# A change to a kernel

A Trainium2 kernel in Tile for eight cores. Each change is traced through the code before it is run; then its result is given, and at the end why.

## The inputs

From the reference program:

~~~python
kernel_name = 'mk_vit_tower_d1_tok_img256_e98e00'
~~~

The reference program's inputs, by name, type and shape, before any split over the cores:

~~~text
x: bfloat16 [4, 64, 512, 64]
L0_tok_W: bfloat16 [256, 1152]
L0_attn_Wq: bfloat16 [256, 256]
L0_attn_bq: bfloat16 [256]
L0_attn_Wk: bfloat16 [256, 256]
L0_attn_bk: bfloat16 [256]
L0_attn_Wv: bfloat16 [256, 256]
L0_attn_bv: bfloat16 [256]
L0_attn_decay: bfloat16 [256]
L0_attn_ln1_g: bfloat16 [256]
L0_attn_ln1_b: bfloat16 [256]
L0_attn_W1: bfloat16 [1024, 256]
L0_attn_b1: bfloat16 [1024]
L0_attn_W2: bfloat16 [256, 1024]
L0_attn_b2: bfloat16 [256]
L0_attn_ln2_g: bfloat16 [256]
L0_attn_ln2_b: bfloat16 [256]
L0_ffn_router_w: bfloat16 [8, 256]
L0_ffn_w1: bfloat16 [8, 256, 256]
L0_ffn_b1: bfloat16 [8, 256]
L0_ffn_w2: bfloat16 [8, 256, 256]
L0_ffn_b2: bfloat16 [8, 256]
~~~

## The kernel

This version passes the check below. Parts that the changes do not touch are left out, as marked.

~~~python
import ml_dtypes
import numpy as np
import concourse.bass as bass
from concourse import mybir
from concourse.libnrt import PhysicalAddress
from concourse.replica_groups import get_dma_mask_from_physical, logical_to_physical_core_id
BF = mybir.dt.bfloat16
F32 = mybir.dt.float32
ACTF = mybir.ActivationFunctionType
ALU = mybir.AluOpType
ENG = mybir.EngineType
GROUPS = [list(range(8))]
EPS = 1e-5
NCH = 4
# ... lines 15 to 29 left out
def _route(arm, src, dst):
    base = arm.logical - arm.logical % 8
    node = arm.pa.node_id
    a = logical_to_physical_core_id(base + src, node)
    b = logical_to_physical_core_id(base + dst, node)
    pa = PhysicalAddress.from_phys(b)
    return dict(pid=pa.pnc, routing_id=pa.rid, dma_engine_mask=get_dma_mask_from_physical(a, b))
def _incs(arm, src, dst):
    return bin(_route(arm, src, dst)["dma_engine_mask"]).count("1")
class Sched:
    LAT = 150.0
    def __init__(self, tags):
# ... lines 42 to 48 stand in the diff
            self.tag_of[key] = tag
            w = list(w) + [key]
        preds = set()
        for key in r:
            preds.update(self.last_w.get(key, ()))
            if key in self.tag_of:
                self.users.setdefault(key, []).append(k)
            self.readers.setdefault(key, []).append(k)
        for key in w:
            preds.update(self.last_w.get(key, ()))
            preds.update(self.readers.get(key, ()))
            if key in self.tag_of:
                self.users.setdefault(key, []).append(k)
# ... lines 62 to 68 stand in the diff
        succ = [[] for _ in range(n)]
        for k, o in enumerate(ops):
            for p in o["preds"]:
                succ[p].append(k)
        prio = [0.0] * n
        for k in range(n - 1, -1, -1):
            o = ops[k]
            prio[k] = o["dur"] + o["post"] + max((prio[s] + self.LAT for s in succ[k]), default=0.0)
        npred = [len(o["preds"]) for o in ops]
        ready = [t0] * n
        avail = {k for k in range(n) if npred[k] == 0}
        free = dict(free0 or {})
        slots = {t: [t0] * b for t, b in self.tags.items()}
        left = {key: len(set(u)) for key, u in self.users.items()}
        rel = {key: 0.0 for key in left}
        uses = [set() for _ in range(n)]
        for key, u in self.users.items():
            for k in u:
                uses[k].add(key)
        out = []
        while avail:
            best = {}
# ... lines 91 to 110 stand in the diff
            for key in uses[k]:
                left[key] -= 1
                rel[key] = max(rel[key], f + o["post"] + self.LAT)
# ... lines 114 to 122 stand in the diff
                    avail.add(x)
# ... lines 124 to 131 stand in the diff
    out = outs[0]
    x = ins["x"]
    pe, act, dve, pool, sp = nc.tensor, nc.scalar, nc.vector, nc.gpsimd, nc.sync
    import contextlib
    with contextlib.ExitStack() as es:
        const = es.enter_context(tc.sbuf_pool(name="const", bufs=1))
        small = es.enter_context(tc.sbuf_pool(name="small", bufs=4))
        PS = {"mm": 2, "tr": 2, "tk": 2, "mo": 2}
# ... lines 140 to 145 left out
        def etile(shape, dt, name, **kw):
            return early.tile(shape, dt, name=name, **kw)
        def ctile(shape, dt, name):
            return const.tile(shape, dt, name=name)
        T = {}
        def ps(key, tag, shape, dt):
            T[key] = psp[tag].tile(shape, dt, name="p_" + tag, tag=tag)
            return T[key]
        tab = ctile([128, 192], BF, "tab")
        tab_d = nc.inline_tensor(_table(), name="own_tab")
        sp.dma_start(out=tab[:], in_=tab_d[:, :])
        ident = tab[:, 0:128]
        wtok = etile([128, 2, 1152], BF, "wtok")
        for a in range(2):
            (act, sp)[a].dma_start(out=wtok[:, a], in_=ins["L0_tok_W"][a * 128:(a + 1) * 128, :])
        xst = etile([128, 64, 4, 32], BF, "xst")
        xs = etile([128, 4, 4, 17, 32], BF, "xs")
        xv = x[0].rearrange("c (m h r) v -> h c m (r v)", h=2, r=4)
        vrow = etile([48, 128], BF, "vrow")
        vecs = [("decay", "L0_attn_decay", 2), ("g1", "L0_attn_ln1_g", 2), ("be1", "L0_attn_ln1_b", 2),
                ("bk", "L0_attn_bk", 2), ("bv", "L0_attn_bv", 2), ("bq", "L0_attn_bq", 2),
# ... lines 167 to 184 stand in the diff
                nm = ("Wk", "Wv", "Wq")[q]
                wnat[nm] = etile([128, 2, 256], BF, nm + "n")
                sp.dma_start(out=wnat[nm][:], in_=ins["L0_attn_" + nm].rearrange("(a p) k -> p a k", p=128))
        xe = ctile([128, 32], BF, "xe")
        for h in range(2):
            sp.dma_start(out=xe[h * 64:(h + 1) * 64], in_=x[0, :, 511, :])
        rwn = etile([8, 256], BF, "rwn")
        sp.dma_start(out=rwn[:], in_=ins["L0_ffn_router_w"][:, :])
        w1n = etile([128, 8, 256], BF, "w1n")
# ... lines 194 to 201 stand in the diff
        ew2 = ctile([128, 8, 2, 256], BF, "ew2")
        sp.dma_start(out=ew1[:], in_=ins["L0_ffn_w1"].rearrange("e (a p) k -> p e a k", p=128))
        sp.dma_start(out=ew2[:], in_=ins["L0_ffn_w2"].rearrange("e (a p) k -> p e a k", p=128))
        hq = ctile([128, NCH, 4, 256], BF, "hq")
        rho = ctile([128, NCH, 4], F32, "rho")
        su1 = ctile([128, NCH, 4], F32, "su1")
        mu0 = ctile([128, NCH, 4], F32, "mu0")
        qd = ctile([128, 2, 2048], BF, "qd")
        rl = ctile([128, 2, 2048], BF, "rl")
        cprev = ctile([128, 2, 32], F32, "cprev")
        w1T = ctile([128, 16, 128], BF, "w1T")
# ... lines 213 to 219 stand in the diff
        mem = etile([128, 2, NCH, 512], F32, "mem")
        wqkv = {nm: etile([128, 4, 128], BF, nm + "T") for nm in ("Wk", "Wv", "Wq")}
        dlo = etile([128, 2, 64], F32, "dlo")
        dhi = etile([128, 2, 33], F32, "dhi")
        dec = etile([128, 2, 512], F32, "dec")
        zrow = etile([128, 64], F32, "zrow")
        wp = etile([128, 2, 16, 64], BF, "wp")
        wT = etile([128, 8, 256], BF, "wT")
        kmat = etile([128, 64, 64], BF, "kmat")
# ... lines 229 to 232 left out
        def V(nm, i):
            return vec[:, vcol[nm] + i:vcol[nm] + i + 1]
        def chunk_of(t, m, j):
            return t[:, m, j * 512:(j + 1) * 512]
        def seg(t, m, j):
            return chunk_of(t, m, j).rearrange("p (v nl i) -> p i nl v", nl=4, i=4)
        def n4(ap):
            return ap.rearrange("p (i nl v) -> p i nl v", i=4, nl=4)
        S = Sched(dict(PS, kT=3, kv=3, vT=3))
# ... lines 242 to 258 stand in the diff
            dve.memset(cl[:, :, 0:1], 0.0)
        S.add("DVE", 500.0, c_misc, w=["misc"])
        def mk_kmat(lo, hi, e):
            idx = tab[:, 0:64]
            e.tensor_tensor(out=kmat[:, lo:hi], in0=tab[:, 128 + lo:128 + hi].unsqueeze(2).to_broadcast([128, hi - lo, 64]),
# ... lines 264 to 283 stand in the diff
            n = len(blocks)
            def f(name=name):
                pt = ps(name, "tr", [128, 4, 128], BF)
# ... lines 287 to 294 stand in the diff
                ch = c2 * 2 + k
                for a in range(2):
                    bl.append(wp[:, a, 2 * ch:2 * ch + 2].rearrange("p t c -> p (t c)"))
            tr4("wtr%d" % c2, wT[:, c2 * 2:c2 * 2 + 2].rearrange("p a b -> p (a b)"), bl, ["wp%d" % (c2 // 2)], "wT%d" % c2,
                ("ACT", "DVE")[c2 % 2])
        sA = {}
        for rp in range(2):
            for par in range(2):
                def f(rp=rp, par=par):
                    p = ps(("we", rp, par), "mm", [128, 2, 256], F32)
                    for k in range(2):
                        for c in range(4):
                            ch = par * 4 + c
# ... lines 308 to 314 stand in the diff
                act.copy(sA[rp][:], T["we", rp, 0][:])
            S.add("ACT", 478.0, g, r=[("we", rp, 0)], w=["sA%d" % rp])
            for s in range(2):
                S.add("DVE", 663.0, lambda rp=rp, s=s: (dve.tensor_add if s == 0 else dve.tensor_sub)(
                    weff[:, rp * 2:rp * 2 + 2, s], sA[rp][:], T["we", rp, 1][:]),
                    r=["sA%d" % rp, ("we", rp, 1)], w=["weff%d%d" % (rp, s)])
        WEFF = ["weff%d%d" % (a, b) for a in range(2) for b in range(2)]
# ... lines 322 to 328 stand in the diff
                dve.tensor_copy(dec[:, m], V("decay", m).to_broadcast([128, 512]))
                dve.memset(dec[:, m].rearrange("p (v n) -> p v n", n=16)[:, :, 0:1], 0.0)
        S.add("DVE", 1000.0, mk_dec, r=["vec"], w=["dec"])
        def mk_pow():
            for m in range(2):
                dve.tensor_tensor_scan(dlo[:, m], V("decay", m).to_broadcast([128, 64]), zrow[:], 1.0, op0=ALU.mult, op1=ALU.add)
            for m in range(2):
                dve.tensor_tensor_scan(dhi[:, m, 1:33], dlo[:, m, 63:64].to_broadcast([128, 32]), zrow[:, 0:32], 1.0,
                                       op0=ALU.mult, op1=ALU.add)
        S.add("DVE", 900.0, mk_pow, r=["vec", "misc"], w=["dpow"])
        for nm in ("Wk", "Wv", "Wq"):
            tr4(nm + "tr", wqkv[nm][:].rearrange("p a b -> p (a b)"),
                [wnat[nm][:, m, k * 128:(k + 1) * 128] for k in range(2) for m in range(2)], [nm], nm + "T",
# ... lines 342 to 350 stand in the diff
            st = ("st", j)
            def mkst(j=j):
                for nm, w in (("st", 24), ("mv", 8), ("uv", 8), ("rr", 8), ("nmu", 4)):
                    T[nm, j] = small.tile([128, w], F32, name=nm, tag=nm)
            for ip in range(2):
                key = ("ph", j, ip)
                need = [("xs", j, i) for i in range(4)] + ([("xs", j + 1, 0)] if ip else [])
                def f(j=j, ip=ip, key=key):
                    p = ps(key, ("tk", "mo")[ip], [128, 2, 256], F32)
                    for k in range(2):
                        n_mm = 0
                        for s in range(2):
                            i = ip * 2 + k + s
                            lo = 4 * j + (1 if i == 4 else 0)
# ... lines 365 to 379 left out
            def f(j=j):
                mv = T["mv", j][:].rearrange("p (i t) -> p i t", t=2)
                dve.tensor_scalar(T["uv", j][:, 0:4], mv[:, :, 1], 1.0 + EPS, EPS * EPS, op0=ALU.mult, op1=ALU.add)
                dve.tensor_scalar(T["uv", j][:, 4:8], mv[:, :, 1], EPS, None, op0=ALU.add)
            S.add("DVE", 142.0, f, r=[("mv", j, 0), ("mv", j, 1)], w=[("uv", j)])
            S.add("Pool", 1650.0, lambda j=j: pool.tensor_tensor(out=T["rr", j][:], in0=T["uv", j][:], in1=mhalf[:], op=ALU.pow),
                  r=[("uv", j), "misc"], w=[("rr", j)])
            S.add("DVE", 80.0, lambda j=j: dve.scalar_tensor_tensor(
# ... lines 388 to 396 stand in the diff
                dve.tensor_mul(rho[:, j], su1[:, j], T["rr", j][:, 4:8])
            S.add("DVE", 330.0, f, r=[("rr", j), ("mv", j, 0), ("nmu", j)], w=[("fx", j)])
            for m in range(2):
                key = ("ht", j, m)
                def f(j=j, m=m, key=key):
                    p = ps(key, "tr", [128, 4, 128], BF)
# ... lines 403 to 411 stand in the diff
                    for k in range(2):
                        pe.matmul(p[:], lhsT=wqkv[nm][:, k * 2 + m], rhs=(seg if nm == "Wq" else chunk_of)(hT, k, j),
                                  start=k == 0, stop=k == 1)
                S.add("PE", 535.0, f, r=[nm + "T", ("hT", j, 0), ("hT", j, 1)], alloc=[(key, "mm")] + list(extra))
# ... lines 416 to 425 stand in the diff
                    dve.scalar_tensor_tensor(T[kvk][:], T[vp][:], V("bv", m), T[kk][:], op0=ALU.add, op1=ALU.mult)
                vk = ("vT", j, m)
                def fa(vk=vk, vp=vp, m=m):
                    T[vk] = early.tile([128, 512], BF, name="vT", tag="vT", bufs=3)
                    act.activation(T[vk][:], T[vp][:], ACTF.Identity, bias=V("bv", m))
# ... lines 431 to 437 stand in the diff
                    S.add("Pool", 1000.0, fb, r=[vk, kk], w=[kvk])
                if j > 0:
                    def f(kvk=kvk, m=m, j=j):
                        first = T[kvk][:].rearrange("p (v n) -> p v n", n=16)[:, :, 0]
                        prev = mem[:, m, j - 1].rearrange("p (v n) -> p v n", n=16)[:, :, 15]
                        dve.scalar_tensor_tensor(first, prev, V("decay", m), first, op0=ALU.mult, op1=ALU.add)
                    S.add("DVE", 100.0, f, r=[("mem", j - 1, m), "vec"], w=[kvk])
                S.add("DVE", 1116.0, lambda kvk=kvk, m=m, j=j: dve.tensor_tensor_scan(
                    mem[:, m, j], dec[:, m], T[kvk][:], 0.0, op0=ALU.mult, op1=ALU.add),
                    r=["dec", kvk], w=[("mem", j, m)])
# ... lines 448 to 462 stand in the diff
                mem[:, m, 3].rearrange("p (v n) -> p v n", n=16)[:, :, 15], 0.0, op0=ALU.mult, op1=ALU.add),
                r=[("mem", 3, m), "dpow", "misc"], w=[("cl", m)])
        S.add("DVE", 70.0, lambda: dve.tensor_copy(csend[:], cl[:, :, 32]), r=[("cl", 0), ("cl", 1)], w=["csend"])
        def f():
            for arm in tc.SwitchCoreId([ENG.Pool], n=256):
                r = arm.logical % 8
                if r % 2 == 0:
                    oc.remote_dma(crecv[:], csend[:], remote_sem=oc.sems[NCH], **_route(arm, r, r + 1))
                else:
                    oc.wait_entry_barrier(synchronizes=[])
                    oc.wait_inc(oc.sems[NCH], _incs(arm, r - 1, r), acquire=[crecv[:]])
        S.add("COLL", 100.0, f, r=["csend", "misc"], w=["crecv"], post=4000.0)
        def f():
            for m in range(2):
                dve.scalar_tensor_tensor(cprev[:, m], dhi[:, m, 0:32], crecv[:, m:m + 1], cl[:, m, 0:32], op0=ALU.mult, op1=ALU.add)
        S.add("DVE", 200.0, f, r=["crecv", ("cl", 0), ("cl", 1), "dpow"], w=["cprev"])
        def qdc(j, m, e):
            o = chunk_of(qd, m, j).rearrange("p (a v) -> p a v", v=32)
            e.tensor_tensor(out=o, in0=o, in1=cprev[:, m].unsqueeze(1).to_broadcast([128, 16, 32]), op=ALU.mult)
# ... lines 482 to 488 left out
        def f():
            p = ps("prw", "tr", [128, 2, 8], BF)
            for k in range(2):
                pe.transpose(p[:, k], rwn[:, k * 128:(k + 1) * 128], tab[0:8, 0:8])
        S.add("PE", 100.0, f, r=["late"], alloc=("prw", "tr"))
        S.add("DVE", 80.0, lambda: dve.tensor_copy(rwT[:], T["prw"][:]), r=["prw"], w=["rwT"])
        dve.memset(crecv[:], 0.0)
        oc = es.enter_context(tc.collective(replica_groups=GROUPS, shared_outs=[crecv[:]] + [e[:] for e in every], sems=NCH + 1))
        order = tc.manual_schedule(engines={ENG.PE, ENG.Activation, ENG.DVE, ENG.Pool})
        order.__enter__()
        free = S.run()
        early_cm.__exit__(None, None, None)
        psum_cm.close()
# ... lines 502 to 508 stand in the diff
            T[key] = late.tile(shape, dt, name=key[0], tag=key[0], bufs=bufs or LT[key[0]])
            return T[key]
        def stats_op(key, mvk, src, rk, ip):
            def f():
                if ip == 0:
                    T[mvk] = small.tile([128, 4, 2], F32, name="bmv", tag="bmv")
                    T[mvk, "s"] = small.tile([128, 4, 6], F32, name="bst", tag="bst")
                for i in (2 * ip, 2 * ip + 1):
                    dve.bn_stats(T[mvk, "s"][:, i], src(i))
                for i in (2 * ip, 2 * ip + 1):
                    dve.bn_aggr(T[mvk][:, i], T[mvk, "s"][:, i])
            S.add("DVE", 850.0, f, r=rk, w=[(mvk, ip)])
        def rstd_ops(mvk, rkey):
            def f():
                T[rkey, "v"] = small.tile([128, 4], F32, name="bve", tag="bve")
                dve.tensor_scalar(T[rkey, "v"][:], T[mvk][:, :, 1], EPS, None, op0=ALU.add)
            S.add("DVE", 71.0, f, r=[(mvk, 0), (mvk, 1)], w=[(rkey, "v")])
            def f():
                T[rkey] = small.tile([128, 4], F32, name="brs", tag="brs")
                pool.tensor_tensor(out=T[rkey][:], in0=T[rkey, "v"][:], in1=mhalf[:, 0:4], op=ALU.pow)
            S.add("Pool", 983.0, f, r=[(rkey, "v")], w=[rkey])
        for j in range(NCH):
            K = lambda nm, j=j: (nm, j)
# ... lines 532 to 542 stand in the diff
                def f(j=j, ip=ip, key=key):
                    p = ps(key, "tk", [128, 2, 256], F32)
                    for k in range(2):
                        lo = j * 512 + (ip * 2 + k) * 128
                        for m in range(2):
                            o = p[:, k, m * 128:(m + 1) * 128]
                            pe.matmul(o, lhsT=rl[:, m, lo:lo + 128], rhs=ident, start=True, stop=False)
                            pe.matmul(o, lhsT=qd[:, m, lo:lo + 128], rhs=ident, start=False, stop=True)
                S.add("PE", 560.0, f, r=[("qd", j, 0), ("qd", j, 1), ("opx", j)][:2 + ip], w=[("opx", j)] if ip == 0 else [],
                      alloc=[(key, "tk")] + ([(K("xt"), "xt")] if ip == 0 else []))
                def f(j=j, ip=ip, key=key):
                    if ip == 0:
                        lt(("xt", j), [128, 4, 256], BF)
                    for k in range(2):
                        i = ip * 2 + k
                        dve.scalar_tensor_tensor(T["xt", j][:, i], hq[:, j, i], rho[:, j, i:i + 1], T[key][:, k],
                                                 op0=ALU.mult, op1=ALU.add)
                if ip == 0:
                    S.add("DVE", 800.0, f, r=[key], w=[("xt", j, 0), K("xt")])
                else:
                    S.add("DVE", 800.0, f, r=[key, ("xt", j, 0)], w=[("xt", j, 1)])
# ... lines 564 to 570 stand in the diff
                mv = T["mv2", j]
                for i in range(4):
                    dve.tensor_scalar(h2[:, i], T["xt", j][:, i], mv[:, i, 0:1], T["r2", j][:, i:i + 1],
                                      op0=ALU.subtract, op1=ALU.mult)
            S.add("DVE", 660.0, f, r=[("r2", j), K("xt"), (("mv2", j), 0), (("mv2", j), 1)], alloc=(K("h2"), "h2"))
            def feat(srck, dstk, j=j, g=None):
                for m in range(2):
                    key = (dstk, "p", j, m)
                    def f(m=m, key=key):
                        p = ps(key, "tr", [128, 4, 128], BF)
                        for i in range(4):
                            pe.transpose(p[:, i], T[srck, j][:, i, m * 128:(m + 1) * 128], ident)
# ... lines 583 to 597 left out
            for fb in range(8):
                key = ("m1", j, fb)
                def f(j=j, fb=fb, key=key):
                    p = ps(key, "mm", [128, 512], F32)
                    for k in range(2):
                        pe.matmul(p[:], lhsT=w1T[:, k * 8 + fb], rhs=T["h2T", j][:, k], start=k == 0, stop=k == 1)
                S.add("PE", 535.0, f, r=H2 + ([("om1", j)] if fb else []), w=[] if fb else [("om1", j)], alloc=[(key, "mm")] + ([(K("g1T"), "g1T")] if fb == 0 else []))
                def f(j=j, fb=fb, key=key):
                    if fb == 0:
                        lt(("g1T", j), [128, 8, 512], BF)
                    act.activation(T["g1T", j][:, fb], T[key][:], ACTF.Relu, bias=V("b1", fb))
                if fb == 0:
                    S.add("ACT", 571.0, f, r=[key], w=[("g1T", j, 0), K("g1T")])
                else:
                    S.add("ACT", 571.0, f, r=[key, ("g1T", j, 0)], w=[("g1T", j, fb)])
            for ip in range(2):
                key = ("m2", j, ip)
                for k2 in range(2):
                    def f(j=j, ip=ip, k2=k2, key=key):
                        if k2 == 0:
                            ps(key, "tk", [128, 2, 256], F32)
                        p = T[key]
# ... lines 620 to 632 stand in the diff
                    dve.tensor_add(T["h1", j][:, ip * 2:ip * 2 + 2], T[key][:], T["xx", j][:, ip * 2:ip * 2 + 2])
                if ip == 0:
                    S.add("DVE", 663.0, f, r=[key, K("xx")], w=[("h1", j, 0), K("h1")])
                else:
                    S.add("DVE", 663.0, f, r=[key, K("xx"), ("h1", j, 0)], w=[("h1", j, 1)])
                stats_op(None, ("mv3", j), lambda i, j=j: T["h1", j][:, i], [("h1", j, ip), K("h1")], ip)
            rstd_ops(("mv3", j), ("r3", j))
            def f(j=j):
                mt = lt(("mt", j), [128, 4, 256], BF)
                mv = T["mv3", j]
                for i in range(4):
                    dve.tensor_scalar(mt[:, i], T["h1", j][:, i], mv[:, i, 0:1], T["r3", j][:, i:i + 1],
                                      op0=ALU.subtract, op1=ALU.mult)
            S.add("DVE", 800.0, f, r=[("r3", j), K("h1"), ("h1", j, 0), ("h1", j, 1), (("mv3", j), 0), (("mv3", j), 1)],
                  alloc=(K("mt"), "mt"))
            def f(j=j):
                a = lt(("acc", j), [128, 4, 256], F32)
                pool.tensor_tensor(out=a[:], in0=T["h1", j][:], in1=T["mt", j][:], op=ALU.add)
# ... lines 651 to 653 left out
            def f(j=j):
                p = ps(("pl", j), "tr", [128, 4, 8], F32)
                for i in range(4):
                    for k in range(2):
                        pe.matmul(p[:, i], lhsT=T["mT", j][:, k, i * 128:(i + 1) * 128], rhs=rwT[:, k], start=k == 0, stop=k == 1)
            S.add("PE", 520.0, f, r=MT, alloc=(("pl", j), "tr"))
            def f(j=j):
                for nm in ("lg", "top", "ex", "th", "cw"):
                    T[nm] = small.tile([128, 4, 8], F32, name=nm, tag=nm)
# ... lines 663 to 671 left out
            def f(j=j):
                R = T["rt", j]
                lg, top, ex, th, cw = (R[k] for k in ("lg", "top", "ex", "th", "cw"))
                dve.tensor_tensor(out=cw[:], in0=lg[:], in1=top[:, :, 1:2].to_broadcast([128, 4, 8]), op=ALU.is_ge)
# ... lines 676 to 683 left out
                S1 = small.tile([128, 4], F32, name="S", tag="S")
# ... lines 685 to 693 left out
            def f(j=j):
                p = ps(("pcT", j), "tr", [8, 4, 128], BF)
                for i in range(4):
                    pe.transpose(p[:, i], T["rt", j]["cwb"][:, i], ident)
            S.add("PE", 280.0, f, r=[("cwb", j)], alloc=(("pcT", j), "tr"))
            def f(j=j):
                T["cT", j] = small.tile([8, 512], BF, name="cT", tag="cT")
                act.copy(T["cT", j][:], T["pcT", j][:].rearrange("p a b -> p (a b)"))
# ... lines 702 to 708 stand in the diff
            S.add("SP", 200.0, f, r=[("cT", j)], alloc=(K("cwB"), "cwB"), post=7500.0)
            for ip in range(2):
                def f(j=j, ip=ip):
                    p = ps(("mo", j, ip), "mo", [128, 2, 256], F32)
                    for k2 in range(2):
                        i = ip * 2 + k2
                        pe.matmul(p[:, k2], lhsT=T["cT", j][:, i * 128:(i + 1) * 128], rhs=eb2[:], start=k2 == 0, stop=False)
                S.add("PE", 270.0, f, r=[("cT", j)] + ([("omo", j)] if ip else []), w=["omoc"] + ([] if ip else [("omo", j)]), alloc=(("mo", j, ip), "mo"))
# ... lines 717 to 719 left out
                    def f(j=j, e=e, fb=fb, key=key):
                        p = ps(key, "mm", [128, 512], F32)
                        for k in range(2):
                            pe.matmul(p[:], lhsT=ew1[:, e, k, fb * 128:(fb + 1) * 128], rhs=T["mT", j][:, k], start=k == 0, stop=k == 1)
                    gk = ("gT", j, e)
                    S.add("PE", 535.0, f, r=MT + ([("oe", j, e)] if fb else []), w=[] if fb else [("oe", j, e), "oec"], alloc=[(key, "mm")] + ([(gk, "gT")] if fb == 0 else []))
                    def f(j=j, e=e, fb=fb, key=key, gk=gk):
                        if fb == 0:
                            lt(gk, [128, 2, 512], BF)
                        act.activation(T[gk][:, fb], T[key][:], ACTF.Gelu, bias=V("eb1", e * 2 + fb))
# ... lines 730 to 733 left out
                    S.add("DVE", 335.0, lambda j=j, e=e, fb=fb, gk=gk: dve.tensor_mul(
                        T[gk][:, fb], T[gk][:, fb], T["cwB", j][:, e]), r=[K("cwB"), gk], w=[(gk, fb)])
                for ip in range(2):
                    def f(j=j, e=e, ip=ip, gk=gk):
                        p = T["mo", j, ip]
                        for k2 in range(2):
                            i = ip * 2 + k2
                            for k in range(2):
                                pe.matmul(p[:, k2], lhsT=T[gk][:, k, i * 128:(i + 1) * 128], rhs=ew2[:, e, k],
                                          start=False, stop=e == 7 and k == 1 and k2 == 1)
                    S.add("PE", 540.0, f, r=[gk, (gk, 0), (gk, 1)], w=[("mo", j, ip)])
            for ip in range(2):
                def f(j=j, ip=ip):
                    if ip == 0:
                        lt(("ob", j), [128, 4, 256], BF)
                    dve.tensor_add(T["ob", j][:, 2 * ip:2 * ip + 2], T["mo", j, ip][:], T["acc", j][:, 2 * ip:2 * ip + 2])
# ... lines 750 to 753 left out
            def f(j=j):
                ob = T["ob", j][:].rearrange("p a b -> p (a b)")
                def dst(r):
                    return out[r // 2].rearrange("(hf v c nl i) d -> hf c nl v (i d)", hf=2, v=32, c=NCH, nl=4)[r % 2, j]
                sp.dma_start(out=dst(0), in_=ob)
                for arm in tc.SwitchCoreId([ENG.Pool, ENG.SP], n=256):
                    r = arm.logical % 8
                    if r:
                        oc.remote_dma(every[j][r - 1], ob, remote_sem=oc.sems[j], **_route(arm, r, 0))
# ... lines 763 to 768 left out
        S.run(t0=min(free["DVE"], free["PE"]), free0=free)
        order.__exit__(None, None, None)
~~~

## The check

Each version is built for the chip and then run in the instruction-level simulator with its race detector on. The run must end, and the outputs must be finite and agree with the reference within bounds. A version can fail by a data race, a semaphore race, a deadlock, NaN or inf, wrong values, a read of memory that it has not written, or a refusal by the build. The simulator fills memory that was never written with NaN and refuses most reads of bytes that still belong to an earlier tile. Tile gives a tile its slot at its first write; tiles of one tag take their slots in the order in which the code first writes them, while other ready work may be reordered; a deadlock over slots is found when the kernel is built. The race detector takes semaphore waits and drains, with what follows from them, as order. Queue order serves between TensorE's matmuls and transposes, except in the row-tile case below; on another engine it does not order a compute instruction's write after an earlier compute instruction's read, whatever the distance. It also counts as data races, when nothing orders them, two engines on one PSUM bank and 32-partition quadrant, reads included; two matmuls from different row tiles of one tiling mode into one bank and quadrant; and two Pool instructions in which different Q7 cores both read or both write the same 16 partitions, the cores being counted from each operand's start partition. A wait on an engine's compute instruction covers its earlier compute instructions. Most reads of SBUF or PSUM bytes last written under another tensor's name are refused, padding included.

## Change 1, to the kernel above

~~~diff
--- before.py
+++ after.py
@@ -42,7 +42,7 @@
         self.ops, self.last_w, self.readers, self.users, self.tag_of = [], {}, {}, {}, {}
         self.tags = tags
         self.bonus = 0.0
-    def add(self, eng, dur, emit, r=(), w=(), alloc=None, post=0.0):
+    def add(self, eng, dur=None, emit=None, r=(), w=(), alloc=None, post=0.0):
         k = len(self.ops)
         alloc = [] if alloc is None else [alloc] if not isinstance(alloc, list) else alloc
         for key, tag in alloc:
@@ -62,7 +62,8 @@
             self.last_w[key] = [k]
             self.readers[key] = []
         preds.discard(k)
-        self.ops.append(dict(eng=eng, dur=dur, emit=emit, preds=preds, alloc=alloc, post=post, bonus=self.bonus, w=list(w)))
+        alts = [(eng, dur, emit)] if isinstance(eng, str) else eng
+        self.ops.append(dict(alts=alts, dur=min(a[1] for a in alts), preds=preds, alloc=alloc, post=post, bonus=self.bonus))
     def run(self, t0=0.0, free0=None, win=120.0):
         ops = self.ops
         n = len(ops)
@@ -91,20 +92,20 @@
             starts = {}
             for k in avail:
                 o = ops[k]
-                s = max(free.get(o["eng"], t0), ready[k])
                 if any(not slots[t] for _, t in o["alloc"]):
                     continue
-                s = max([s] + [min(slots[t]) for _, t in o["alloc"]])
-                starts[k] = s
-                e = o["eng"]
-                best[e] = min(best.get(e, 1e18), s)
-            assert starts, ("no slot can become free", [(ops[k]["eng"], ops[k]["alloc"]) for k in avail], {t: [k for k in left if self.tag_of[k] == t and 0 < left[k] < len(set(self.users[k]))] for t in slots if not slots[t]})
+                s = max([ready[k]] + [min(slots[t]) for _, t in o["alloc"]])
+                alt = min(o["alts"], key=lambda a: max(s, free.get(a[0], t0)) + a[1])
+                s = max(s, free.get(alt[0], t0))
+                starts[k] = s, alt
+                best[alt[0]] = min(best.get(alt[0], 1e18), s)
+            assert starts, "no slot can become free"
             eng = min(best, key=lambda e: best[e])
-            cand = [k for k in starts if ops[k]["eng"] == eng and starts[k] <= best[eng] + win]
+            cand = [k for k in starts if starts[k][1][0] == eng and starts[k][0] <= best[eng] + win]
             k = max(cand, key=lambda k: (prio[k] + ops[k]["bonus"], -k))
             o = ops[k]
-            s = starts[k]
-            f = s + o["dur"]
+            s, alt = starts[k]
+            f = s + alt[1]
             free[eng] = f
             for _, t in o["alloc"]:
                 slots[t].remove(min(slots[t]))
@@ -114,9 +115,10 @@
                 if left[key] == 0:
                     slots[self.tag_of[key]].append(rel[key])
             avail.discard(k)
-            out.append((s, k))
+            out.append((s, k, alt))
             for x in succ[k]:
-                lat = (60.0 if eng != "PE" else 0.0) if ops[x]["eng"] == eng else self.LAT
+                same = all(a[0] == eng for a in ops[x]["alts"])
+                lat = (60.0 if eng != "PE" else 0.0) if same else self.LAT
                 ready[x] = max(ready[x], f + o["post"] + lat)
                 npred[x] -= 1
                 if npred[x] == 0:
@@ -124,8 +126,8 @@
         assert len(out) == n
         self.out = out
         out.sort(key=lambda a: (a[0], a[1]))
-        for _, k in out:
-            ops[k]["emit"]()
+        for _, _, alt in out:
+            alt[2]()
         return free
 def kernel(tc, ins, outs):
     nc = tc.nc
@@ -167,18 +169,19 @@
                 ("g2", "L0_attn_ln2_g", 2), ("be2", "L0_attn_ln2_b", 2), ("b1", "L0_attn_b1", 8),
                 ("eb1", "L0_ffn_b1", 16)]
         vcol = {}
+        vdma = []
         row = 0
         for nm, key, n in vecs:
             vcol[nm] = row
             src = ins[key]
             src = (src.rearrange("e f -> (e f)") if len(src.shape) == 2 else src).rearrange("(a p) -> a p", p=128)
-            pool.dma_start(out=vrow[row:row + n, :], in_=src)
+            vdma.append((row, n, src))
             row += n
         NV = row
         wnat = {}
         for q in range(4):
             for h in range(2):
-                (sp if h == 0 else act).dma_start(
+                sp.dma_start(
                     out=xst[h * 64:(h + 1) * 64, q * 16:(q + 1) * 16].rearrange("c m r v -> c m (r v)"),
                     in_=xv[h, :, q * 16:(q + 1) * 16])
             if q < 3:
@@ -194,8 +197,8 @@
         sp.dma_start(out=w1n[:], in_=ins["L0_attn_W1"].rearrange("(a p) k -> p a k", p=128))
         w2n = etile([128, 2, 1024], BF, "w2n")
         sp.dma_start(out=w2n[:], in_=ins["L0_attn_W2"].rearrange("(a p) k -> p a k", p=128))
-        b2row = ctile([1, 256], BF, "b2row")
-        sp.dma_start(out=b2row[:], in_=ins["L0_attn_b2"].rearrange("(o k) -> o k", o=1))
+        b2B = ctile([128, 256], BF, "b2B")
+        sp.dma_start(out=b2B[:], in_=ins["L0_attn_b2"].rearrange("(o k) -> o k", o=1).to_broadcast([128, 256]))
         eb2 = ctile([8, 256], BF, "eb2")
         sp.dma_start(out=eb2[:], in_=ins["L0_ffn_b2"][:, :])
         ew1 = ctile([128, 8, 2, 256], BF, "ew1")
@@ -213,7 +216,6 @@
         w2T = ctile([128, 16, 128], BF, "w2T")
         rwT = ctile([128, 2, 8], BF, "rwT")
         vec = ctile([128, 48], F32, "vec")
-        ones = ctile([1, 128], BF, "ones")
         mhalf = ctile([128, 8], F32, "mhalf")
         hT = etile([128, 2, 2048], BF, "hT")
         qP = etile([128, 2, 2048], BF, "qP")
@@ -242,17 +244,15 @@
         X_AT = {0: 17600.0, 1: 21000.0, 2: 24400.0, 3: 27500.0}
         def arrive(key, t):
             S.add("dma_" + key, t, lambda: None, w=[key])
-        arrive("tab", 2800.0)
+        arrive("tab", 2300.0)
         arrive("W", 4200.0)
-        arrive("vrow", 14000.0)
         for q in range(4):
-            arrive("x%d" % q, 7500.0 + 3400.0 * q)
+            arrive("x%d" % q, 7200.0 + 3300.0 * q)
         for i, nm in enumerate(("Wk", "Wv", "Wq")):
             arrive(nm, 9000.0 + 3400.0 * i)
         arrive("late", 20000.0)
         arrive("late2", 24000.0)
         def c_misc():
-            dve.memset(ones[:], 1.0)
             dve.memset(mhalf[:], -0.5)
             dve.memset(zrow[:], 0.0)
             dve.memset(dhi[:, :, 0:1], 1.0)
@@ -264,20 +264,38 @@
                             in1=fold[:].unsqueeze(1).to_broadcast([128, hi - lo, 64]), op=ALU.mult)
         fold = etile([128, 64], BF, "fold")
         S.add("DVE", 100.0, lambda: dve.tensor_add(fold[:], tab[:, 0:64], tab[:, 64:128]), r=["tab"], w=["fold"])
-        for g in range(4):
-            eng, e, d = ("DVE", dve, 1150.0) if g in (0, 2) else ("Pool", pool, 1900.0)
-            S.add(eng, d, lambda g=g, e=e: mk_kmat(g * 16, (g + 1) * 16, e), r=["tab", "fold"], w=["kmat%d" % g])
+        for g in range(8):
+            S.add([("DVE", 600.0, lambda g=g: mk_kmat(g * 8, (g + 1) * 8, dve)),
+                   ("Pool", 960.0, lambda g=g: mk_kmat(g * 8, (g + 1) * 8, pool))], r=["tab", "fold"], w=["kmat%d" % g])
+        for g in range(2):
+            def f(g=g):
+                for lo, n, src in vdma[5 * g:5 * g + 5]:
+                    pool.dma_start(out=vrow[lo:lo + n, :], in_=src)
+            S.add("Pool", 2600.0, f, r=["kmat%d" % q for q in range(8)], w=["vrow%d" % g], post=2200.0)
         wv = wtok[:].rearrange("p a (k c) -> p a k c", c=64)
-        def mk_wp(par):
+        def mk_wp(par, cp):
             for a in range(2):
                 if par == 0:
-                    dve.tensor_copy(wp[:, a, 0:5], wv[:, a, 0:9:2])
-                    dve.tensor_copy(wp[:, a, 5:8], wv[:, a, 11:16:2])
+                    cp(wp[:, a, 0:5], wv[:, a, 0:9:2])
+                    cp(wp[:, a, 5:8], wv[:, a, 11:16:2])
                 else:
-                    act.copy(wp[:, a, 8:12], wv[:, a, 1:8:2])
-                    act.copy(wp[:, a, 12:16], wv[:, a, 10:17:2])
-        S.add("DVE", 700.0, lambda: mk_wp(0), r=["W"], w=["wp0"])
-        S.add("ACT", 1700.0, lambda: mk_wp(1), r=["W"], w=["wp1"])
+                    cp(wp[:, a, 8:12], wv[:, a, 1:8:2])
+                    cp(wp[:, a, 12:16], wv[:, a, 10:17:2])
+        for par in range(2):
+            S.add([("DVE", 810.0, lambda par=par: mk_wp(par, dve.tensor_copy)), ("ACT", 1300.0, lambda par=par: mk_wp(par, act.copy))],
+                  r=["W"], w=["wp%d" % par])
+        warm = etile([128, 512], BF, "warm")
+        dve.memset(warm[:], 0.0)
+        def f():
+            p = ps("warm", "mm", [128, 512], F32)
+            for _ in range(9):
+                pe.matmul(p[:], lhsT=warm[:, 0:128], rhs=warm[:], start=True, stop=True)
+        S.add("PE", 3900.0, f, alloc=("warm", "mm"))
+        def bias_evac(eng, o, i, b):
+            if eng == "ACT":
+                act.activation(o, i, ACTF.Identity, bias=b)
+            else:
+                dve.tensor_scalar(o, i, b, None, op0=ALU.add)
         def evac(eng, o, i):
             (act.copy if eng == "ACT" else dve.tensor_copy)(o, i)
         def tr4(name, dst, blocks, rkeys, wkey, eng):
@@ -287,8 +305,8 @@
                 for k, b in enumerate(blocks):
                     pe.transpose(pt[:, k], b, ident)
             S.add("PE", 70.0 * n, f, r=rkeys + ["tab"], alloc=(name, "tr"))
-            S.add(eng, 478.0 if eng == "ACT" else 663.0, lambda: evac(eng, dst, T[name][:, 0:n].rearrange("p a b -> p (a b)")),
-                  r=[name], w=[wkey])
+            S.add([(e, d, lambda e=e: evac(e, dst, T[name][:, 0:n].rearrange("p a b -> p (a b)")))
+                   for e, d in (("ACT", 478.0), ("DVE", 331.0))], r=[name], w=[wkey])
         for c2 in range(4):
             bl = []
             for k in range(2):
@@ -308,7 +326,7 @@
                             r = rp * 2 + k
                             pe.matmul(p[:, k], lhsT=kmat[:, (ch * 4 + r) * 2:(ch * 4 + r) * 2 + 2].rearrange("p h c -> p (h c)"),
                                       rhs=wT[:, ch], start=c == 0, stop=c == 3)
-                S.add("PE", 1400.0, f, r=["wT%d" % (2 * par), "wT%d" % (2 * par + 1), "kmat%d" % (2 * par), "kmat%d" % (2 * par + 1)],
+                S.add("PE", 1400.0, f, r=["wT%d" % (2 * par), "wT%d" % (2 * par + 1)] + ["kmat%d" % (4 * par + q) for q in range(4)],
                       alloc=(("we", rp, par), "mm"))
             def g(rp=rp):
                 sA[rp] = etile([128, 2, 256], F32, "sA%d" % rp)
@@ -322,7 +340,7 @@
         def f():
             p = ps("vtr", "tr", [128, 48], BF)
             pe.transpose(p[:, 0:NV], vrow[0:NV, :], tab[0:NV, 0:NV])
-        S.add("PE", 70.0, f, r=["vrow", "tab"], alloc=("vtr", "tr"))
+        S.add("PE", 70.0, f, r=["vrow0", "vrow1", "tab"], alloc=("vtr", "tr"))
         S.add("DVE", 120.0, lambda: dve.tensor_copy(vec[:, 0:NV], T["vtr"][:, 0:NV]), r=["vtr"], w=["vec"])
         def mk_dec():
             for m in range(2):
@@ -342,9 +360,9 @@
                 "ACT" if nm == "Wv" else "DVE")
         for j in range(NCH):
             for i in range(4):
-                S.add(*(("DVE", 200.0) if j == 0 else ("Pool", 560.0)), lambda i=i, j=j: (dve if j == 0 else pool).tensor_copy(
-                    xs[:, :, i, 4 * j:4 * j + 4], xst[:, 16 * j + i:16 * j + i + 13:4].rearrange("p m r v -> p r m v")),
-                    r=["x%d" % j], w=[("xs", j, i)])
+                S.add([(nm, d, lambda i=i, j=j, e=e: e.tensor_copy(
+                    xs[:, :, i, 4 * j:4 * j + 4], xst[:, 16 * j + i:16 * j + i + 13:4].rearrange("p m r v -> p r m v")))
+                    for nm, e, d in (("DVE", dve, 202.0), ("Pool", pool, 550.0))], r=["x%d" % j], w=[("xs", j, i)])
         S.add("DVE", 150.0, lambda: dve.tensor_copy(xs[:, :, 0, 16], xe[:].unsqueeze(1).to_broadcast([128, 4, 32])),
               r=["late"], w=[("xs", 4, 0)])
         for j in range(NCH):
@@ -388,9 +406,12 @@
                 T["nmu", j][:], T["mv", j][:].rearrange("p (i t) -> p i t", t=2)[:, :, 0], -1.0, T["rr", j][:, 0:4],
                 op0=ALU.mult, op1=ALU.mult), r=[("rr", j), ("mv", j, 0)], w=[("nmu", j)])
             for i in range(4):
-                S.add("ACT", 451.0, lambda j=j, i=i: act.activation(
+                S.add([("ACT", 451.0, lambda j=j, i=i: act.activation(
                     hq[:, j, i], T["ph", j, i // 2][:, i % 2], ACTF.Identity, bias=T["nmu", j][:, i:i + 1],
-                    scale=T["rr", j][:, i:i + 1]), r=[("nmu", j), ("ph", j, i // 2)], w=[("hq", j, i)])
+                    scale=T["rr", j][:, i:i + 1])),
+                    ("DVE", 396.0, lambda j=j, i=i: dve.tensor_scalar(
+                        hq[:, j, i], T["ph", j, i // 2][:, i % 2], T["rr", j][:, i:i + 1], T["nmu", j][:, i:i + 1],
+                        op0=ALU.mult, op1=ALU.add))], r=[("nmu", j), ("ph", j, i // 2)], w=[("hq", j, i)])
             def f(j=j):
                 dve.tensor_copy(mu0[:, j], T["mv", j][:].rearrange("p (i t) -> p i t", t=2)[:, :, 0])
                 dve.tensor_mul(su1[:, j], T["uv", j][:, 0:4], T["rr", j][:, 0:4])
@@ -403,9 +424,12 @@
                     for i in range(4):
                         pe.transpose(p[:, i], hq[:, j, i, m * 128:(m + 1) * 128], ident)
                 S.add("PE", 280.0, f, r=[("hq", j, i) for i in range(4)], alloc=(key, "tr"))
-                S.add("ACT", 664.0, lambda j=j, m=m, key=key: act.activation(
+                S.add([("ACT", 664.0, lambda j=j, m=m, key=key: act.activation(
                     seg(hT, m, j), T[key][:].rearrange("p i (nl v) -> p i nl v", nl=4), ACTF.Identity, bias=V("be1", m),
-                    scale=V("g1", m)), r=[key, "vec"], w=[("hT", j, m)])
+                    scale=V("g1", m))),
+                    ("DVE", 663.0, lambda j=j, m=m, key=key: dve.tensor_scalar(
+                        seg(hT, m, j), T[key][:].rearrange("p i (nl v) -> p i nl v", nl=4), V("g1", m), V("be1", m),
+                        op0=ALU.mult, op1=ALU.add))], r=[key, "vec"], w=[("hT", j, m)])
             def proj(nm, m, j, key, extra=()):
                 def f():
                     p = ps(key, "mm", [128, 512], F32)
@@ -416,10 +440,10 @@
             for m in range(2):
                 kk, kp, vp, kvk = ("kT", j, m), ("kp", j, m), ("vp", j, m), ("kv", j, m)
                 proj("Wk", m, j, kp, [(kk, "kT"), (kvk, "kv")])
-                def f(kk=kk, kp=kp, m=m):
+                def f(e, kk=kk, kp=kp, m=m):
                     T[kk] = early.tile([128, 512], BF, name="kT", tag="kT", bufs=3)
-                    act.activation(T[kk][:], T[kp][:], ACTF.Identity, bias=V("bk", m))
-                S.add("ACT", 571.0, f, r=[kp, "vec"], w=[kk])
+                    bias_evac(e, T[kk][:], T[kp][:], V("bk", m))
+                S.add([("ACT", 571.0, lambda f=f: f("ACT")), ("DVE", 663.0, lambda f=f: f("DVE"))], r=[kp, "vec"], w=[kk])
                 proj("Wv", m, j, vp)
                 def f(kk=kk, vp=vp, kvk=kvk, m=m):
                     T[kvk] = early.tile([128, 512], BF, name="kv", tag="kv", bufs=3)
@@ -431,7 +455,7 @@
                 def fb(kk=kk, vk=vk, kvk=kvk):
                     T[kvk] = early.tile([128, 512], BF, name="kv", tag="kv", bufs=3)
                     pool.tensor_tensor(out=T[kvk][:], in0=T[vk][:], in1=T[kk][:], op=ALU.mult)
-                if j == NCH - 1:
+                if j != 1:
                     S.add("DVE", 663.0, f, r=[vp, kk], w=[kvk])
                 else:
                     S.add("ACT", 571.0, fa, r=[vp, "vec"], alloc=(vk, "vT"))
@@ -448,15 +472,16 @@
             for m in range(2):
                 qk = ("qp", j, m)
                 proj("Wq", m, j, qk)
-                S.add("ACT", 571.0, lambda j=j, m=m, qk=qk: act.activation(
-                    chunk_of(qP, m, j), T[qk][:], ACTF.Identity, bias=V("bq", m)), r=[qk, "vec"], w=[("q", j, m)])
-                S.add("Pool", 1930.0, lambda j=j, m=m: pool.tensor_tensor(
+                S.add([(e, d, lambda j=j, m=m, qk=qk, e=e: bias_evac(e, chunk_of(qP, m, j), T[qk][:], V("bq", m)))
+                       for e, d in (("ACT", 571.0), ("DVE", 663.0))], r=[qk, "vec"], w=[("q", j, m)])
+                S.add("Pool", 995.0, lambda j=j, m=m: pool.tensor_tensor(
                     out=n4(chunk_of(qd, m, j)), in0=n4(chunk_of(qP, m, j)),
                     in1=dlo[:, m, 16 * j:16 * j + 16].rearrange("p (nl i) -> p i nl", i=4).unsqueeze(3).to_broadcast([128, 4, 4, 32]),
                     op=ALU.mult), r=[("q", j, m), "dpow"], w=[("qd", j, m)])
-                S.add("DVE", 602.0, lambda j=j, m=m: dve.tensor_tensor(
+                S.add([(nm, d, lambda j=j, m=m, e=e: e.tensor_tensor(
                     out=n4(chunk_of(rl, m, j)), in0=mem[:, m, j].rearrange("p (v nl i) -> p i nl v", nl=4, i=4),
-                    in1=n4(chunk_of(qP, m, j)), op=ALU.mult), r=[("q", j, m), ("mem", j, m)], w=[("rl", j, m)])
+                    in1=n4(chunk_of(qP, m, j)), op=ALU.mult)) for nm, e, d in (("DVE", dve, 602.0), ("Pool", pool, 1100.0))],
+                    r=[("q", j, m), ("mem", j, m)], w=[("rl", j, m)])
         for m in range(2):
             S.add("DVE", 110.0, lambda m=m: dve.tensor_tensor_scan(
                 cl[:, m, 1:33], dlo[:, m, 63:64].to_broadcast([128, 32]),
@@ -502,7 +527,7 @@
         PS = {"mm": 3, "tr": 1, "tk": 2, "mo": 2}
         for t, b in PS.items():
             psp[t] = es.enter_context(tc.psum_pool(name="psb_" + t, bufs=b))
-        LT = dict(xt=2, xx=2, h2=2, h2T=2, g1T=2, h1=2, mt=2, acc=2, mT=2, cwB=2, gT=3, ob=2)
+        LT = dict(xt=2, xx=2, h2=2, h2T=2, g1T=2, h1=2, mt=2, acc=3, mT=3, cwB=3, gT=4, ob=2)
         late = es.enter_context(tc.sbuf_pool(name="late", bufs=2, reuse_waits="tile"))
         S = Sched(dict(PS, **LT))
         def lt(key, shape, dt, bufs=None):
@@ -532,11 +557,12 @@
             S.bonus = -5000.0 * j
             if j > 0:
                 for m in range(2):
-                    S.add("Pool", 1930.0, lambda j=j, m=m: qdc(j, m, pool), w=[("qd", j, m)])
+                    S.add([("Pool", 1107.0, lambda j=j, m=m: qdc(j, m, pool)), ("DVE", 602.0, lambda j=j, m=m: qdc(j, m, dve))],
+                          w=[("qd", j, m)])
             def f(j=j):
                 t = lt(("xx", j), [128, 4, 256], F32)
                 for i in range(4):
-                    pool.tensor_scalar(t[:, i], hq[:, j, i], su1[:, j, i:i + 1], mu0[:, j, i:i + 1], op0=ALU.mult, op1=ALU.add)
+                    pool.scalar_tensor_tensor(t[:, i], hq[:, j, i], su1[:, j, i:i + 1], b2B[:], op0=ALU.mult, op1=ALU.add)
             S.add("Pool", 2110.0, f, alloc=(K("xx"), "xx"))
             for ip in range(2):
                 key = ("px", j, ip)
@@ -564,7 +590,9 @@
                 stats_op(None, ("mv2", j), lambda i, j=j: T["xt", j][:, i], [("xt", j, ip), ("xt", j)], ip)
             rstd_ops(("mv2", j), ("r2", j))
             def f(j=j):
-                pool.tensor_tensor(out=T["xx", j][:], in0=T["xx", j][:], in1=T["xt", j][:], op=ALU.add)
+                for i in range(4):
+                    pool.scalar_tensor_tensor(T["xx", j][:, i], T["xx", j][:, i], mu0[:, j, i:i + 1], T["xt", j][:, i],
+                                              op0=ALU.add, op1=ALU.add)
             S.add("Pool", 2071.0, f, r=[K("xt"), ("xt", j, 0), ("xt", j, 1)], w=[K("xx")])
             def f(j=j):
                 h2 = lt(("h2", j), [128, 4, 256], BF)
@@ -620,13 +648,12 @@
                         i = ip * 2 + k2
                         for k in range(8):
                             pe.matmul(p[:, k2], lhsT=T["g1T", j][:, k, i * 128:(i + 1) * 128],
-                                      rhs=w2T[:, 2 * k:2 * k + 2].rearrange("p a b -> p (a b)"), start=k == 0, stop=False)
-                        pe.matmul(p[:, k2], lhsT=ones[:], rhs=b2row[:], start=False, stop=True)
+                                      rhs=w2T[:, 2 * k:2 * k + 2].rearrange("p a b -> p (a b)"), start=k == 0, stop=k == 7)
                     rk = [("g1T", j, q) for q in range(8)] + [K("g1T")]
                     if k2 == 0:
-                        S.add("PE", 1215.0, f, r=rk + ([("om2", j)] if ip else []), w=[] if ip else [("om2", j)], alloc=[(key, "tk")] + ([(K("h1"), "h1")] if ip == 0 else []))
+                        S.add("PE", 1080.0, f, r=rk + ([("om2", j)] if ip else []), w=[] if ip else [("om2", j)], alloc=[(key, "tk")] + ([(K("h1"), "h1")] if ip == 0 else []))
                     else:
-                        S.add("PE", 1215.0, f, r=rk, w=[key])
+                        S.add("PE", 1080.0, f, r=rk, w=[key])
                 def f(j=j, ip=ip, key=key):
                     if ip == 0:
                         lt(("h1", j), [128, 4, 256], F32)
@@ -702,7 +729,7 @@
             S.add("ACT", 478.0, f, r=[("pcT", j)], w=[("cT", j)])
             def f(j=j):
                 d = dram.tile([8, 512], BF, name="cTd", tag="cTd")
-                sp.dma_start(out=d[:], in_=T["cT", j][:])
+                act.dma_start(out=d[:], in_=T["cT", j][:])
                 b = lt(("cwB", j), [128, 8, 512], BF)
                 sp.dma_start(out=b[:].rearrange("p e t -> p (e t)"),
                              in_=d[:].rearrange("e t -> (e t)").unsqueeze(0).to_broadcast([128, 4096]))
~~~

### Trace

**Step 1. Hunks in order.**
- `add`/`run`: an op may hold alternatives `(eng, dur, emit)`. The scheduler chooses one and emits `alt[2]()`.
- Vector loads: `vdma` collects them, and two Pool ops issue them into `vrow`. All `xst` loads go to `sp`.
- `b2row` and `ones` go, and `b2B` [128, 256] arrives by a broadcast DMA.
- Arrival estimates change. `kmat` has 8 pieces, `wp` a choice of engine, and `warm` is a new SBUF tile with a PSUM tile of tag "mm".
- `tr4`, `hq`, `hT`, `kT`, `qP`, `xs`, `rl` and later `qd` get engine choices. `kv` takes the Pool path only for j = 1.
- Late bufs: acc, mT and cwB 3, gT 4.
- `xx` takes b2 and mu0 on Pool, and the b2 matmul goes.
- The `cTd` store moves to `act`.

**Step 2. Can emission put a consumer before its producer?** Emission is by `out.sort(key=lambda a: (a[0], a[1]))`, and Tile derives dependences from that order. A successor has `ready[x] = max(ready[x], f + o["post"] + lat)`, where lat is 0, 60 or 150. `f = s + alt[1]` has a positive duration, so its start is strictly later. Take "fold" on DVE followed by a kmat piece with two engines: `same` is False, lat is 150, and the piece starts at least 250 after fold starts. The PE-to-PE case has lat 0 but a duration of at least 70. A mixed-engine op takes its start after choosing: `s = max(s, free.get(alt[0], t0))`. The order remains topological.

**Step 3. Do slots stay sound?** An allocation starts no earlier than `min(slots[t])`, and a slot returns at `rel[key]`, the end of all users plus 150. In emission order no tag therefore has more live tiles than bufs. kT is reserved at the Wk matmul and first written by the bias evacuation, so the reservation covers more than the real life. For j = 0, m = 0 and 1 take two of the three kT slots; a third goes to (1,0). Each kk depends on its own kp and on "vec", and the product releases it. The kv chain needs `("mem", j - 1, m)`, whose op has the longer critical path. Nothing printed makes three later holders wait on an unreserved earlier one, though the greedy choice is not proved by hand for every start time.

**Step 4. Python of the alternatives.** `S.add([...], r=..., w=...)` leaves `dur=None`, and `isinstance(eng, str)` separates the forms. `min(o["alts"], key=...)` never compares lambdas. Loop variables are bound by defaults: `g=g`, `par=par`, `e=e`, `qk=qk`. In the kT case `lambda f=f: f("ACT")` captures the right `f` before it is redefined for kv. The three-tuple `out` is unpacked as `for _, _, alt in out`. These close.

**Step 5. Are all vectors loaded?** The list is decay, g1, be1, bk, bv, bq, g2, be2, b1, eb1: ten entries. `vdma[5 * g:5 * g + 5]` takes 0–4 and 5–9. Rows are 8·2 + 8 + 16 = 40 = NV, and the last piece is rows 24–39. The transpose reads `vrow[0:NV, :]` and lists both "vrow0" and "vrow1", so it is emitted after both; Tile supplies the DMA waits.

**Step 6. kmat and wp.** Pieces g = 0, 3, 7 cover 0–7, 24–31, 56–63. For par 0, the largest slice end is (3·4+3)·2+2 = 32 (exclusive), inside pieces 0–3; for par 1 it is 64, inside 4–7. `"kmat%d" % (4 * par + q)` matches. `mk_wp(par, cp)` writes the same slices as before.

**Step 7. warm.** `dve.memset(warm[:], 0.0)` is traced before the matmuls that read it, under the same name. [128, 512] F32 is one bank, and nine matmuls with `start=True` overwrite it; TensorE writes follow queue order. Its only user is the PE op, so `left` reaches 0 and the slot returns. Nobody reads the result.

**Step 8. Could ACT and DVE collide in a PSUM bank?** `hq` i = 0 may run on ACT and i = 1 on DVE, both reading one `ph` tile [128, 2, 256] F32, a whole bank. The Trainium skill's PSUM page says even two reads there collide. Tile's same-bank tracking within a tensor serializes two engines, so the pair gets a wait. The other choices evacuate a whole tile by one engine.

**Step 9. Operands of the new forms.** DVE `tensor_scalar` computes ph·rr + nmu, matching `scale`/`bias`; for hT it is g1 then be1. Both scalars are F32, and one PSUM tensor input is allowed. Pool alternatives read only SBUF: tab, fold, xst, mem, qP, qd, cprev. All start at partition 0, so each Q7 core keeps its own partitions. `seg` has three free dimensions, as the `rl` operands have.

**Step 10. Is b2 counted once?** `xx = hq*su1 + b2B`, then `xx + mu0 + xt`, then h1 = m2 + xx. The sum is the old one with b2 moved out of the matmul. The accumulation is now `start=k == 0, stop=k == 7`, eight terms, closed. b2B rows are 128 copies of one source row by the DMA. `mu0[:, j, i:i + 1]` was written in phase one. Pool `scalar_tensor_tensor` takes SBUF tensors and an F32 [128, 1] scalar; the Trainium skill does not say whether Pool has this instruction, which is the remaining build risk.

**Step 11. The `act.dma_start`.** It is emitted in the "SP" op, after the ACT copy that writes cT. The `sp` load reads `d`, another issuing engine, and needs the store's completion. The Trainium skill's DMA page gives only the completion semaphore as order; `d` is a Tile DRAM tile, so the write-then-read gets that wait. ACT in manual order waits only on earlier work, so no cycle forms.

**Step 12. Space.** The late tags grow by 4 + 2 + 8 + 2 = 16 KiB to about 102 KiB. They take the place of the early pool, whose printed tiles alone (xst 16, xs 17, mem 16, hT 8, qP 8, kmat 8 and the rest) are about as large. warm adds 1 KiB; b2B occupies what b2row reserved. `weff`, `cl`, `csend` and `crecv` stand in left-out lines, so the total cannot be formed.

**Step 13. Late tile order.** With gT = 4, writes of "oec" order the expert starts, and "omoc" orders the mo tiles. More buffers than before only loosen waits. With mT and cwB at 3, chunk 3 reuses a slot after all its users. Same-engine slot reuse, such as DVE writing kT after DVE read it, goes through Tile's tile release.

**Step 14. Weighing.** No certain fault was found. The riskiest new access is the ACT/DVE pair on one `ph` bank, closed by Tile's bank tracking over emission order. The remaining doubts are the Pool `scalar_tensor_tensor` at build, the late space total, and a slot dead end in the greedy scheduler. The forecast is that it passes.

Verdict before the run: it passes the check (chance of passing: 73 in 100).

### Result

The version was refused by the build.

~~~text
ValueError: I-1262: Engine Pool is invalid for TensorScalarPtr instruction. Must be DVE. A scalar_tensor_tensor runs only on the Vector engine (DVE), and the compiler refuses the program. Use nc.vector.scalar_tensor_tensor
~~~

## Trying a fix

Step 10 named this build risk: the message refuses `scalar_tensor_tensor` on Pool (I-1262), which change 1 uses twice for `xx`. The repair needs Pool forms: `tensor_scalar` restores `su1` and `mu0`, one `tensor_tensor` adds broadcast `b2B`, another adds `xt`. The removed bias matmul stays removed.

~~~diff
--- before.py
+++ after.py
@@ -563,5 +563,6 @@
                 t = lt(("xx", j), [128, 4, 256], F32)
                 for i in range(4):
-                    pool.scalar_tensor_tensor(t[:, i], hq[:, j, i], su1[:, j, i:i + 1], b2B[:], op0=ALU.mult, op1=ALU.add)
+                    pool.tensor_scalar(t[:, i], hq[:, j, i], su1[:, j, i:i + 1], mu0[:, j, i:i + 1], op0=ALU.mult, op1=ALU.add)
+                pool.tensor_tensor(out=t[:], in0=t[:], in1=b2B[:].unsqueeze(1).to_broadcast([128, 4, 256]), op=ALU.add)
             S.add("Pool", 2110.0, f, alloc=(K("xx"), "xx"))
             for ip in range(2):
@@ -591,7 +592,5 @@
             rstd_ops(("mv2", j), ("r2", j))
             def f(j=j):
-                for i in range(4):
-                    pool.scalar_tensor_tensor(T["xx", j][:, i], T["xx", j][:, i], mu0[:, j, i:i + 1], T["xt", j][:, i],
-                                              op0=ALU.add, op1=ALU.add)
+                pool.tensor_tensor(out=T["xx", j][:], in0=T["xx", j][:], in1=T["xt", j][:], op=ALU.add)
             S.add("Pool", 2071.0, f, r=[K("xt"), ("xt", j, 0), ("xt", j, 1)], w=[K("xx")])
             def f(j=j):
~~~

Both refused calls go, and the Pool forms left are used in the passing kernel, a broadcast operand included. Each term still enters `xx` once. Engines, duration estimates and reservations stay, so the greedy order is unchanged, and no tile is added. The added Pool operation makes the 2110.0 estimate low, which affects no dependence. The main doubt is a race or a space fault that the refusal hid in the rest of the large change. Chance of passing: 77 in 100.

The patched version passed the check.

The run confirms that the two Pool calls were the fault that stopped the build, and that the doubts about a race or space did not come true in the check; the patched version was not run on a chip. The patch cures the fault. It gives up the fused additions: `b2B` needs its own Pool instruction. Keeping the fused form on `dve` was another way, untried. Neither hunk was tested alone.

## Why change 1 failed

The deciding rule comes from the build's message: an engine must have the instruction, whatever its operands are, and this fused form exists on DVE alone. Before the change the bias came through a matmul, so Pool could build `xx` by `tensor_scalar` and add `xt` by `tensor_tensor`. Both ops name only "Pool", so no choice of the scheduler could avoid the refusal.

On a chip. The build refuses this version, so no program exists and nothing reaches a chip.

The trace in hindsight. Step 10 reached the place and stopped. Its sentence that Pool `scalar_tensor_tensor` takes SBUF tensors and an F32 scalar is false, since Pool cannot run the instruction at all; the same sentence left open whether Pool has it. Step 14 then ranked the ACT/DVE pair on `ph` above that doubt, though step 8 had already closed the pair.

The printed code gave a warning. Every printed `scalar_tensor_tensor` before the change is issued on `dve`: `nmu`, `kv`, the carry into `first`, `cprev` and `xt`. For compute on Pool the printed kernel uses `tensor_tensor`, `tensor_scalar` and `tensor_copy`. That does not prove the rule, but it marks the two calls as the change's one new pairing of instruction and engine on Pool.

Step 14's doubts about space and slots are not borne out: the patched version keeps the same `LT`, scheduler and duration estimates, and it passed.

To carry over. When a change issues an instruction on an engine on which the kernel has not used it, check that the engine has the instruction as well as that its operands are allowed. For `scalar_tensor_tensor` the build accepts only DVE.
